# A change to a kernel

A Trainium2 kernel in raw Bass. Each change is traced through the code before it is run; then its result is given, and at the end why.

## The inputs

From the reference program:

~~~python
kernel_name = 'mk_xattn_ffn_d1_seqx_r4_08d96b'
~~~

The reference program's inputs, by name, type and shape:

~~~text
x: float32 [16, 256, 256]
ctx_1024: float32 [16, 256, 256]
L0_xattn_w_q: float32 [256, 256]
L0_xattn_w_k: float32 [256, 256]
L0_xattn_w_v: float32 [256, 256]
L0_xattn_w_o: float32 [256, 256]
L0_ffn_q_node_w: float32 [15, 256]
L0_ffn_q_node_b: float32 [15]
L0_ffn_q_w1: float32 [16, 256, 64]
L0_ffn_q_b1: float32 [16, 64]
L0_ffn_q_w2: float32 [16, 64, 256]
L0_ffn_q_b2: float32 [16, 256]
L0_ffn_k_node_w: float32 [15, 256]
L0_ffn_k_node_b: float32 [15]
L0_ffn_k_w1: float32 [16, 256, 64]
L0_ffn_k_b1: float32 [16, 64]
L0_ffn_k_w2: float32 [16, 64, 256]
L0_ffn_k_b2: float32 [16, 256]
L0_ffn_v_node_w: float32 [15, 256]
L0_ffn_v_node_b: float32 [15]
L0_ffn_v_w1: float32 [16, 256, 64]
L0_ffn_v_b1: float32 [16, 64]
L0_ffn_v_w2: float32 [16, 64, 256]
L0_ffn_v_b2: float32 [16, 256]
~~~

## The kernel

This version passes the check below. Parts that the changes do not touch are left out, as marked.

~~~python
from contextlib import ExitStack
import concourse.bass as bass
import numpy as np
from concourse import mybir
FP, BF, FR, I32 = mybir.dt.float32, mybir.dt.bfloat16, mybir.dt.float32r, mybir.dt.int32
ALU, ACT, AX = mybir.AluOpType, mybir.ActivationFunctionType, mybir.AxisListType
P = 128
NB, S, D = 16, 256, 256
T = S // P
C = D // P
NH = 16
DK = D // NH
# ... lines 13 to 15 left out
TREES, LEAVES, NODES, HID = 3, 16, 15, 64
# ... lines 17 to 19 left out
BLOCKS = (NTOK - LEAVES) // RUN + LEAVES
# ... lines 21 to 30 left out
PAIRS = NH // 2
# ... lines 32 to 35 left out
RING = 3
SLOTS = 0, 1, 2, 4, 5, 6
# ... lines 38 to 43 left out
XB = 8
QB = XB // 2
AHEAD = 2
TABLE2 = 3, 7
PAIRB = BLOCKS // 2
QUADB = BLOCKS // 4
W2, B1 = C * HID, C * HID + D
WROW = B1 + 1
def build(nc, x, ctxT, wqT, wkT, wvT, woT, nodeT, nodeb, leafw1, leafw2, out):
    ctx = ExitStack()
    scope = ExitStack()
    with ctx:
        def sb(name, shape, dt=FP, at=ctx):
            return at.enter_context(nc.sbuf_tensor(name, shape, dt))
        def sem(name):
            return ctx.enter_context(nc.semaphore(name))
        def sems(name, n=2):
            return [sem(f"{name}{i}") for i in range(n)]
# ... lines 62 to 65 left out
        ident = sb("ident", [P, P])
# ... lines 67 to 108 left out
        vp = [at(f"vp{i}", [P, T, NH, 32]) for i in range(2)]
# ... lines 110 to 117 left out
        x1 = [at(f"x1{i}", [P, T, D]) for i in range(2)]
        xn2T = at("xn2T", [P, C * S])
        st1, st2 = at("st1", [P, T, 6]), at("st2", [P, T, 6])
        mv1, mv2 = at("mv1", [P, T, 2]), at("mv2", [P, T, 2])
# ... lines 122 to 124 left out
        g2 = at("g2", [P, T * TREES, NODES, 2])
        l2, l3 = at("l2", [P, T * TREES, 4]), at("l3", [P, T * TREES, 8])
        oh = [at(f"oh{i}", [P, T * TREES * LEAVES], BF) for i in range(2)]
        xn2s = [at(f"xn2s{i}", [P, T, D]) for i in range(RING)]
        b2raw, zero = at("b2raw", [P, TREES, D]), at("zero", [P, 3 * D])
        scope.close()
        tables = sb("tables", [P, 2 * LEAVES * WROW])
        wl = [wl0[:]] + [tables[:, t * LEAVES * WROW:(t + 1) * LEAVES * WROW].rearrange("p (l n) -> p l n", l=LEAVES)
                         for t in range(2)]
        wb1 = [sb(f"wb1{i}", [P, 2, W2]) for i in range(UP)]
        wb2 = [sb(f"wb2{i}", [P, WROW - W2]) for i in range(UP)]
        xb = [sb(f"xb{i}", [P, 4, D]) for i in range(QB)]
        xbT = [sb(f"xbT{i}", [P, C, 4, P]) for i in range(2)]
        hT = [sb(f"hT{i}", [P, 2, P]) for i in range(2)]
        yb = [sb(f"yb{i}", [P, 4, D]) for i in range(QB)]
        q_all, k_all = (sb(n, [P, NB, T * D]) for n in ("q_all", "k_all"))
        carved = [0]
        def carve(n, *shape):
            first = carved[0]
            carved[0] += n
            assert carved[0] <= 2 * LEAVES * WROW
            part = tables[:, first:first + n]
            return part.rearrange("p (t d) -> p t d", t=shape[0]) if shape else part
        vr = [carve(T * D, T) for _ in range(U)]
        qT, kT = ([carve(C * S) for _ in range(2)] for _ in "qk")
        pr = [carve(T * S, T) for _ in range(2)]
        prT = [carve(T * S, T) for _ in range(2)]
        m2, mb2, sum2, rsum2 = ([carve(T) for _ in range(2)] for _ in range(4))
        x1r = [carve(T * D, T) for _ in range(U)]
        res = [carve(T * D, T) for _ in range(U)]
        consts, weights, vp_ones = sem("consts"), sem("weights"), sem("vp_ones")
# ... lines 156 to 162 stand in the diff
         g_step, lvl2, lvl3, oh_sb, rank_ps, alloc, alloc_const) = (
            sem(n) for n in
            ("stats1 aggr1 var1 rstd1 xn_done xnT_ps xnT_sb q_ps qh_sb ql_sb k_ps kh_sb kl_sb "
             "v_ps v_sb s_ps max_sb mT_ps mh_sb ml_sb st_ps exp_sb pv_ps nd_sb ndT_ps rden_sb a_sb aT_ps aT_sb "
             "wo_ps x1_sb stats2 aggr2 var2 rstd2 xn2_sb xn2T_ps xn2T_sb node_ps sc_sb "
             "g_step lvl2 lvl3 oh_sb rank_ps alloc alloc_const").split())
        stacked = [sems(f"stacked_r{r}_") for r in range(4)]
        unloaded = sems("unloaded")
        passed = sem("passed")
        m_row, k_factor, q_factor = sem("m_row"), sem("k_factor"), sem("q_factor")
        k_rows, q_rows = sems("k_rows"), sems("q_rows")
        x1_out = sems("x1_out")
        owned_sb, leafcol_sb, leafdiag_sb, leaf_ps, leaves = (
            sem(n) for n in "owned_sb leafcol_sb leafdiag_sb leaf_ps leaves".split())
        scat = [sems(f"scat{t}_", RING) for t in range(TREES)]
        (xbT_ps, xbT_sb, h_ps, h_sb, y_ps, y_sb, w_cp, b2_zero, b2_in, b2_hi, b2_lo, b2_sb, pmod_sb, sel_sb2) = (
            sem(n) for n in ("xbT_ps xbT_sb h_ps h_sb y_ps y_sb w_cp b2_zero b2_in b2_hi b2_lo b2_sb pmod_sb "
                             "sel_sb2").split())
        xb_in, y_out = sems("xb_in", QB), sems("y_out", QB)
        xb_first = sem("xb_first")
        q_in, k_in, k_late = sem("q_in"), sem("k_in"), sems("k_late", NB - KB)
        v_in = sems("v_in", U)
        (tq_ps, qT_sb, tk_ps, kT_sb, s2_ps, m2_sb, mb2_sb, e2_sb, rs2_sb, pT_ps, pT_sb, o_ps,
         res_sb) = (sem(n) for n in ("tq_ps qT_sb tk_ps kT_sb s2_ps m2_sb mb2_sb e2_sb rs2_sb "
                                     "pT_ps pT_sb o_ps res_sb").split())
        x1r_in, r_out = sems("x1r_in", U), sems("r_out", U)
        def ge(eng, semaphore, value):
            if not isinstance(value, int) or value > 0:
                eng.wait_ge(semaphore, value)
        def apart(eng):
            eng.sem_inc(passed)
        def pipeline(step):
            for b in range(NB + 3):
                step(b, b // 2, b % 2)
        def zero_from(b):
            return 3 * (b + 2) if b <= 4 else 18 + 2 * (b - 4)
        def by_page(ap):
            return ap.rearrange("(s g) d -> s g d", g=BLOCKS)
        def al(m, k):
# ... lines 202 to 207 stand in the diff
            return S_BANKS if PAIRS * b + p >= PAIRS * (NB - 2) + 5 and p % 2 == 1 else ST_BANKS
        def has(b, k):
            return 0 <= b + k < NB
        def upto(b, k):
            return min(b + k + 1, NB)
        def ge_edge(eng, semaphore, b, k):
# ... lines 214 to 220 stand in the diff
        @block.sync
        def _(sp):
            def load_x(b, s):
                ge(sp, xn_done, T * (b - 1))
                sp.dma_start(xt[s][:], x[bass.ds(b * S, S), :].rearrange("(t p) d -> p t d", p=P)).then_inc(x_in[s], 16)
            def load_c(b, s):
                ge(sp, v_ps, b - 1)
                sp.dma_start(ct[s][:], ctxT[bass.ds(b * D, D), :].rearrange("(c p) k -> p c k", p=P)).then_inc(c_in[s], 16)
            def load_xr(b, s):
                ge(sp, x1_sb, b - 1)
                sp.dma_start(xr[s][:], x[bass.ds(b * S, S), :].rearrange("(t p) d -> p t d", p=P)).then_inc(xr_in[s], 16)
            def landed(n):
                return 16 * STACKS * n
            def unload(b, n, s, m):
                hi, lo, hi_sem, lo_sem = ((q_hi, q_lo, qh_sb, ql_sb), (k_hi, k_lo, kh_sb, kl_sb))[m]
                if m == 0:
                    for r in range(4):
                        ge(sp, stacked[r][s], landed(n))
                sp.wait_ge(hi_sem, b + 1)
                sp.wait_ge(lo_sem, b + 1)
                for r, part in enumerate((hi, lo, hi) if m == 0 else (hi, lo)):
                    sp.dma_start(parts_dram[s][m, :, r].rearrange("c p k -> p c k"), part[s][:].bitcast(FP)).then_inc(unloaded[s], 16)
            def stack(b, s, r, ms=(0, 1)):
                ge(sp, st_ps, PAIRS * (b - 2) + 2 * r + 2)
                c, par = r // HQ, r % HQ
                hs = slice(4 * r, 4 * r + 4)
                for m, full in enumerate((q4, k4)):
                    src = parts_dram[s][m, c].rearrange("r (d e n) k -> e (r d) (n k)", e=HQ, n=4)[par]
                    if m in ms:
                        for x in range(2):
                            first = x * DK if m == 0 else 0
                            sp.dma_start(full[s][2 * DK * x:2 * DK * (x + 1), hs, :].bitcast(FP).rearrange("p h k -> p (h k)"),
# ... lines 253 to 265 stand in the diff
                for half in (0, HID):
                    sp.dma_start(wl[t][half:half + HID, ls, W2:WROW], leafw2[t, 0:HID, ls, :]).then_inc(wt_late[t], 16)
            def first_weights(k):
                ls = slice(k * LEAVES // FIRST, (k + 1) * LEAVES // FIRST)
                sp.dma_start(wl0[:, ls, 0:W2], leafw1[0, :, ls, :]).then_inc(wt_late[0], 16)
                for half in (0, HID):
                    sp.dma_start(wl0[half:half + HID, ls, W2:WROW], leafw2[0, 0:HID, ls, :]).then_inc(wt_late[0], 16)
                if k == 0:
                    sp.wait_ge(b2_zero, 1)
                    for row in range(0, P, 32):
                        sp.dma_start(b2raw[row:row + LEAVES, :, :],
                                     leafw2[:, HID, :, 0:D].rearrange("t l d -> l t d")).then_inc(b2_in, 16)
            def step(b, n, u):
                if b == NB - 1:
                    sp.wait_ge(ml_sb, b + 1)
                    sp.wait_ge(st_ps, PAIRS * (b - 1))
                    sp.dma_start(q4[u][KN + 1:KM, :, :].bitcast(FP), m_lo[0:NH, :].bitcast(FP)).then_inc(m_row, 16)
                if has(b, 3):
                    load_x(b + 3, 1 - u)
                if has(b, 1):
                    stack(b + 1, 1 - u, 2)
                if has(b, 1):
# ... lines 288 to 297 stand in the diff
                    ge(sp, x1_sb, b - 1)
                    sp.dma_start(x1_dram[bass.ds((b - 2) * S, S), :].rearrange("(t p) d -> p t d", p=P),
                                 x1[u][:]).then_inc(x1_out[u], 16)
                if has(b, 2):
                    sp.wait_ge(unloaded[u], UNLOADS * (n + 1) + 16 * QP)
                    unload(b + 2, n + 1, u, 1)
                    stack(b + 2, u, 0, ms=(0,))
                    sp.wait_ge(unloaded[u], UNLOADS * (n + 2))
                    stack(b + 2, u, 0, ms=(1,))
                if has(b, 3):
                    load_c(b + 3, 1 - u)
                if has(b, 2):
                    stack(b + 2, u, 1)
                if 0 <= b - 4 < FIRST:
                    first_weights(b - 4)
                if b >= NB - 1:
                    sp.wait_ge(xn_done, T * NB)
                    sp.wait_ge(v_ps, NB)
                    if b <= NB + 1:
# ... lines 317 to 324 stand in the diff
                    load_c(b, b)
                unload(0, 0, 0, 1)
                load_x(2, 0)
                sp.wait_ge(unloaded[0], 16 * KP)
                for r in range(4):
                    stack(0, 0, r, ms=(1,))
                unload(0, 0, 0, 0)
                sp.wait_ge(unloaded[0], UNLOADS)
                for r in range(2):
                    stack(0, 0, r, ms=(0,))
                unload(1, 0, 1, 1)
                for r in range(2, 4):
                    stack(0, 0, r, ms=(0,))
                sp.wait_ge(unloaded[1], 16 * KP)
                unload(1, 0, 1, 0)
                for r in range(2):
                    stack(1, 1, r, ms=(1,))
                load_c(2, 0)
                sp.wait_ge(unloaded[1], UNLOADS)
                for r in range(2):
                    stack(1, 1, r, ms=(0,))
                sp.wait_ge(consts, NCONST)
                for b in (-2, -1):
                    zero_pages(b)
            ramp()
            pipeline(step)
            for s in range(2):
                sp.wait_ge(x1_out[s], 16 * (NB // 2))
# ... lines 353 to 358 stand in the diff
                    sp.dma_start(xb[0][:, 0:2, :], rows[:, 0:2, :]).then_inc(xb_first, 16)
                    sp.dma_start(xb[0][:, 2:4, :], rows[:, 2:4, :]).then_inc(xb_in[0], 16)
                else:
                    sp.dma_start(xb[q % QB][:], rows).then_inc(xb_in[q % QB], 16)
# ... lines 363 to 378 stand in the diff
                    load_quad(q + QB + AHEAD)
                store_quad(q)
                if q in TABLE2:
                    load_table(2, 2 + TABLE2.index(q))
            def rows(ap, b):
                return ap[bass.ds(b * S, S), :].rearrange("(t p) d -> p t d", p=P)
            def load_x1r(i, u):
                b = i * U + u
                ge(sp, res_sb, T * (b - U + 1))
                sp.dma_start(x1r[u][:], rows(x1_dram, b)).then_inc(x1r_in[u], 16)
            def store_final(i, u):
                b = i * U + u
                sp.wait_ge(res_sb, T * (b + 1))
                sp.dma_start(rows(out, b), res[u][:]).then_inc(r_out[u], 16)
            sp.wait_ge(y_sb, TREES * QUADB)
            for u in range(U):
                load_x1r(0, u)
            for i in range(1, NB // U):
                for u in range(U):
                    store_final(i - 1, u)
                    load_x1r(i, u)
            for u in range(U):
                store_final(NB // U - 1, u)
            for u in range(U):
                sp.wait_ge(r_out[u], 16 * (NB // U))
        @block.tensor
        def _(pe):
            mm = nc.tensor.matmul
            def project(ps, w, actT):
                for o in range(C):
                    for c in range(C):
# ... lines 410 to 412 left out
            def scores(b, n, u, j):
# ... lines 414 to 418 left out
                ge(pe, max_sb, PAIRS * (b + 1) + j)
# ... lines 420 to 424 left out
            def scores_T(b, u, p):
                if p == 0:
                    pe.wait_ge(m_row, 32 * (b + 1))
                turn = PAIRS * b + p
                ge(pe, exp_sb, turn if turn < PAIRS * (NB - 2) + 5 else turn - 1)
# ... lines 430 to 434 left out
            def weigh(b, u, r):
                c, par = r // HQ, r % HQ
                pe.wait_ge(exp_sb, PAIRS * b + 2 * r + 2)
# ... lines 438 to 441 left out
                for kt in range(T):
                    for g in range(4):
                        t = 4 * r + g
                        last = mm(W_BANKS[par][32 * g:32 * g + 32, c * S + kt * P:c * S + S],
                                  vp[u][:, kt, t, :],
                                  pt[:, t, 0:S] if kt == 0 else pt[:, t, S:S + P],
                                  start=(kt == 0), stop=(kt == 1))
                last.then_inc(pv_ps, 1)
            def rows_of(b, par):
                pe.wait_ge(nd_sb, HQ * (b - 1) + par + 1)
                for t in range(T):
                    for c in range(C):
                        last = nc.tensor.transpose(W_BANKS[par][:, (t * C + c) * P:(t * C + c) * P + P],
                                                   nd[par][:, c * S + t * P:c * S + t * P + P], ident[:])
# ... lines 456 to 466 left out
            def maxima_T(b, u):
                pe.wait_ge(max_sb, PAIRS * (b + 1))
                ge(pe, xnT_sb, upto(b, 2))
                ge_edge(pe, sc_sb, b, -3)
                for t in range(T):
                    last = nc.tensor.transpose(G6[0:NH, t * P:t * P + P], mneg[u][:, t, :], ident[:])
# ... lines 473 to 476 left out
            def step(b, n, u):
                for j in range(PAIRS):
# ... lines 479 to 484 left out
                    if j < LAG and has(b, -1):
                        scores_T(b - 1, 1 - u, j + PAIRS - LAG)
                    if j == 3 + lag(b) and has(b, 0):
                        weigh(b, u, 0)
                    if j == 0 and b >= NB:
                        rank(b, u)
                        if b > NB:
                            warm(IDLE[2 if b == NB + 1 else 5])
                    if j in (0, 2) and has(b, -1) and not (j == 0 and b == NB - 1):
                        weigh(b - 1, 1 - u, j // 2 + 1)
                    if j == 0 and has(b, 0) and b < NB - 1:
                        maxima_T(b, u)
                    if j == 0 and b == NB - 1:
                        weigh(b - 1, 1 - u, 1)
                    if j == 1 and has(b, 2):
                        pe.wait_ge(xnT_sb, b + 3)
                        ge(pe, x1_sb, upto(b, -2))
                        ge_edge(pe, v_sb, b, 0)
                        ge_edge(pe, kl_sb, b, 1)
                        project(G7, wq, lambda c: xnT[:, c * S:c * S + S]).then_inc(q_ps, 1)
                    if j == 2 and has(b, -3) and b < NB:
                        rank(b, u)
                    if j == 3 and has(b, 2):
                        pe.wait_ge(c_in[u], 16 * (n + 2))
                        pe.wait_ge(qh_sb, b + 3)
                        pe.wait_ge(ql_sb, b + 3)
                        project(G7, wk, lambda c: ct[u][:, c, :]).then_inc(k_ps, 1)
                    if j == 3 and has(b, -1):
                        weigh(b - 1, 1 - u, 3)
                    if j == 4 and has(b, -1):
                        rows_of(b, 0)
                    if j == 4 and has(b, -2):
                        pe.wait_ge(xn2_sb, T * (b - 1))
                        if has(b, -3):
                            pe.wait_ge(alloc, al(b - 3, 3))
                        ge_edge(pe, ml_sb, b, 0)
# ... lines 521 to 527 stand in the diff
                    if j == 5 and has(b, -1):
                        rows_of(b, 1)
                        if b == NB:
                            warm(IDLE[0])
                    if j == 5 and has(b, 1):
                        pe.wait_ge(c_in[1 - u], 16 * (n + 1 + u))
                        pe.wait_ge(kh_sb, upto(b, 2))
                        pe.wait_ge(kl_sb, upto(b, 2))
                        ge_edge(pe, x1_sb, b, -2)
                        for t in range(T):
                            for c in range(C):
                                last = mm(G7[:, t * D:t * D + D], ct[1 - u][:, c, t * P:t * P + P], wv[:, c, :],
                                          start=(c == 0), stop=(c == C - 1))
                        last.then_inc(v_ps, 1)
                    if j == 6 and has(b, -1):
                        pe.wait_ge(a_sb, HQ * b)
                        for t in range(T):
                            for c in range(C):
                                last = nc.tensor.transpose(W_BANKS[1][:, c * S + t * P:c * S + t * P + P],
                                                           arow[:, t, c * P:c * P + P], ident[:])
                        last.then_inc(aT_ps, 1)
                    if j == 6 and has(b, -2):
                        pe.wait_ge(xn2T_sb, b - 1)
                        for t in range(T):
                            for c in range(C):
                                last = mm(G6[:, t * 64:t * 64 + TREES * NODES], xn2T[:, c * S + t * P:c * S + t * P + P],
                                          ndT[:, c, :], start=(c == 0), stop=(c == C - 1))
                        last.then_inc(node_ps, 1)
                        if b == NB + 1:
                            warm(IDLE[4])
                    if j == 7 and has(b, 0) and b < NB - 1:
                        scores_T(b, u, 4)
                    if j == 7 and has(b, -1):
# ... lines 561 to 568 left out
                        if b == NB:
                            warm(IDLE[1])
                    if j == 7 and has(b, 3):
# ... lines 572 to 575 left out
                        for t in range(T):
                            for c in range(C):
                                last = nc.tensor.transpose(G6[:, c * S + t * P:c * S + t * P + P],
                                                           xn[1 - u][:, t, c * P:c * P + P], ident[:])
# ... lines 580 to 593 left out
            def transpose_in(b):
                pe.wait_ge(xn_done, T * (b + 1))
                ge(pe, xnT_sb, b)
                for t in range(T):
                    for c in range(C):
                        last = nc.tensor.transpose(G6[:, c * S + t * P:c * S + t * P + P],
                                                   xn[b % 2][:, t, c * P:c * P + P], ident[:])
                last.then_inc(xnT_ps, 1)
            def ramp():
# ... lines 603 to 631 left out
                for j in range(PAIRS):
# ... lines 633 to 642 left out
            warm(IDLE[6])
            Q = TREES * QUADB
            def block_T(q):
                w = q % QB
                if q == 0:
                    pe.wait_ge(xb_first, 16)
                else:
                    pe.wait_ge(xb_in[w], 16 * (q // QB + 1))
                ge(pe, xbT_sb, q)
                for m in range(4):
                    if q == 0 and m == 2:
                        pe.wait_ge(xb_in[0], 16)
                    for c in range(C):
                        last = nc.tensor.transpose(banks[c][:, m * P:m * P + P], xb[w][:, m, c * P:c * P + P], ident[:])
                last.then_inc(xbT_ps, 1)
            def block_h(q):
# ... lines 659 to 667 left out
                last.then_inc(h_ps, 1)
            def block_out(q):
# ... lines 670 to 674 left out
                for r in range(2):
# ... lines 676 to 679 left out
                    for e in range(2):
                        half, page = slice(e * HID, (e + 1) * HID), 4 * q + 2 * e + r
                        last = mm(pairs[2 + q % 2][:, e, r * D:r * D + D], sel[half, page:page + 1].to_broadcast([HID, P]),
                                  b2t[half, q // QUADB, :], start=False, stop=True)
                last.then_inc(y_ps, 1)
# ... lines 685 to 694 left out
            def transposes(i, u):
# ... lines 696 to 701 left out
                for ps, src, done, free in ((banks[0], q_all, tq_ps, qT_sb), (banks[1], k_all, tk_ps, kT_sb)):
                    ge(pe, free, b)
                    for t in range(T):
                        for c in range(C):
                            last = nc.tensor.transpose(ps[:, c * S + t * P:c * S + t * P + P],
                                                       src[:, b, t * D + c * P:t * D + c * P + P], ident[:])
                    last.then_inc(done, 1)
# ... lines 709 to 718 left out
            def probs_T(i, u):
# ... lines 720 to 722 left out
                for qt in range(T):
                    for kt in range(T):
                        last = nc.tensor.transpose(banks[4 + w][:, kt * S + qt * P:kt * S + qt * P + P],
                                                   pr[w][:, qt, kt * P:kt * P + P], ident[:])
# ... lines 727 to 753 left out
        def _(act):
            def exps(b, p):
                act.wait_ge(st_ps, PAIRS * b + p + 1)
                if p % 2 == 0:
                    ge(act, pv_ps, 4 * (b - 1) + p // 2 + 1)
                nc.scalar.activation(pt[:, 2 * p:2 * p + 2, :], st_banks(b, p)[:, :, 0:S + P], ACT.Exp,
                                     scale=SC).then_inc(exp_sb, 1)
            def weighed(b, par):
                act.wait_ge(pv_ps, 4 * (b - 1) + 3 + par)
                ge(act, ndT_ps, HQ * (b - 2) + par + 1)
                nc.scalar.copy(nd[par][:], W_BANKS[par][:]).then_inc(nd_sb, 1)
            def step(b, n, u):
                for j in range(PAIRS):
# ... lines 767 to 791 left out
                    if j == 6 and has(b, 1):
                        act.wait_ge(v_ps, b + 2)
                        ge(act, pv_ps, 4 * b)
                        nc.scalar.copy(vp[1 - u][:].rearrange("p t h c -> p (t h) c")[:, :, 0:DK],
# ... lines 796 to 798 left out
                    if j < LAG and has(b, -1) and not (j == 1 and b == NB - 1):
                        exps(b - 1, j + PAIRS - LAG)
                    if j == 1 and has(b, 0):
                        act.wait_ge(mh_sb, b + 1)
                        ge(act, st_ps, PAIRS * (b - 1))
# ... lines 804 to 808 left out
                        else:
                            exps(b - 1, j + PAIRS - LAG)
# ... lines 811 to 815 left out
            def high(part, ps, ready, count, done):
                act.wait_ge(ready, count)
                nc.scalar.copy(part[:].rearrange("p c k -> p (c k)"), ps[:]).then_inc(done, 1)
            def ramp():
# ... lines 820 to 832 left out
                nc.scalar.copy(vp[0][:].rearrange("p t h c -> p (t h) c")[:, :, 0:DK],
# ... lines 834 to 836 left out
            def copy_xT(q):
                act.wait_ge(xbT_ps, q + 1)
                ge(act, h_ps, q - 1)
                nc.scalar.copy(xbT[q % 2][:].rearrange("p c m k -> p c (m k)"), pairs[0][:]).then_inc(xbT_sb, 1)
            def relu(q):
                act.wait_ge(h_ps, q + 1)
                ge(act, y_ps, q - 1)
# ... lines 844 to 846 left out
            def copy_y(q):
                act.wait_ge(y_ps, q + 1)
                ge(act, y_out[q % QB], 16 * (q // QB))
                nc.scalar.copy(yb[q % QB][:].rearrange("p (e r) d -> p e (r d)", e=2), pairs[2 + q % 2][:]).then_inc(y_sb, 1)
            Q = TREES * QUADB
# ... lines 852 to 887 left out
        def _(v):
# ... lines 889 to 919 left out
            def residual(b, n, u):
# ... lines 921 to 924 left out
                nc.vector.tensor_tensor(x1[u][:].rearrange("p t d -> p (t d)"), G7[:],
# ... lines 926 to 932 left out
            def residual_stats(b, u):
                v.wait_ge(x1_sb, b - 1)
                for t in range(T):
                    nc.vector.bn_stats(st2[:, t, :], x1[u][:, t, :]).then_inc(stats2, 1)
                v.wait_ge(stats2, T * (b - 1))
                ge(v, rstd2, b - 2)
                apart(v)
                for t in range(T):
                    nc.vector.bn_aggr(mv2[:, t, :], st2[:, t, :]).then_inc(aggr2, 1)
            def step(b, n, u):
                for j in range(PAIRS):
                    if j == 0 and b == NB - 1:
                        max_rows(b)
                    if j == 0 and has(b, -2):
                        residual(b, n, u)
                    if j == 6 and b == NB:
                        for part in (5, 6):
                            allocate(b - 3, part)
                    if j == 7 and has(b, -2):
                        tree(b, n, u)
                    if has(b, 1):
                        v.wait_ge(s_ps, PAIRS * (b + 1) + j + 1)
                        if j == 0:
                            ge(v, mT_ps, b)
                        for t, cols in ((1, slice(0, S)), (0, slice(S, S + P))):
                            last = nc.vector.tensor_reduce(mneg[1 - u][:, t, 2 * j:2 * j + 2], S_BANKS[:, :, cols],
                                                           axis=AX.X, op=ALU.max, negate=True)
                        last.then_inc(max_sb, 1)
                    if j == 0 and has(b, -2):
                        residual_stats(b, u)
                    if j == 0 and has(b, 0) and b < NB - 1:
                        max_rows(b)
                    if j == 0 and b >= NB:
                        for part in (3, 4):
                            allocate(b - 3, part)
                    if j == 2 and has(b, 2):
                        low_part(b, u, q_hi, q_lo, qh_sb, ql_sb)
# ... lines 970 to 980 stand in the diff
                    if j == 5 and has(b, 3):
                        norm_out(b + 3, 1 - u)
                    if j == 3 and has(b, -3) and b < NB:
                        allocate(b - 3, 3)
                    if j == 3 and has(b, 3):
                        norm_in(b + 3, n + 1 + u, 1 - u)
                    if j == 3 and has(b, -3) and b < NB:
                        allocate(b - 3, 4)
                    if j in (5, 6) and has(b, -3) and b < NB:
                        allocate(b - 3, j)
                    if j == 2 and b > NB:
                        for part in (5, 6):
                            allocate(b - 3, part)
                    if b == NB - 1 and j in (1, 2, 5):
                        output_bias((1, 2, 5).index(j))
                    if j == 4 and has(b, 2):
                        low_part(b, u, k_hi, k_lo, kh_sb, kl_sb)
                    if j == 4 and has(b, -1):
                        divide(b, 0)
            def output_bias(t):
                if t == 0:
                    v.wait_ge(b2_in, 16 * 4)
                    v.wait_ge(v_ps, NB)
                    nc.vector.tensor_scalar(pmod_i[:], pgno_i[:], 5, None, ALU.logical_shift_right).then_inc(pmod_sb, 1)
                    v.wait_ge(pmod_sb, 1)
                    nc.vector.scalar_tensor_tensor(pmod[:], pmod_i[:], -32.0, pgno[:], ALU.mult, ALU.add).then_inc(pmod_sb, 1)
                nc.vector.tensor_copy(b2t[:, t, :], b2raw[:, t, :]).then_inc(b2_hi, 1)
                v.wait_ge(b2_hi, t + 1)
                ge(v, b2_sb, 2 * (t - 1))
                nc.vector.tensor_tensor(wv[:, t % 2, :], b2raw[:, t, :], b2t[:, t, :].bitcast(FP), ALU.subtract).then_inc(b2_lo, 1)
                v.wait_ge(b2_lo, t + 1)
                for row in (32, 96):
                    nc.vector.tensor_copy(b2t[row:row + 32, t, :], wv[row:row + 32, t % 2, :]).then_inc(b2_sb, 1)
            def tree(b, n, u):
# ... lines 1015 to 1024 left out
                for lvl, (dst, done) in enumerate(((l2[:], lvl2), (l3[:], lvl3),
                                                   (oh[u][:].rearrange("p (r l) -> p r l", l=LEAVES), oh_sb))):
                    m = 2 << lvl
                    if done is oh_sb:
# ... lines 1029 to 1031 left out
                    nc.vector.tensor_tensor(dst.rearrange("p r (m e) -> p r m e", e=2),
                                            src.unsqueeze(3).to_broadcast([P, R, m, 2]),
                                            g2[:, :, m - 1:2 * m - 1, :], ALU.mult).then_inc(done, 1)
                    if done is not oh_sb:
                        v.wait_ge(done, b - 1)
# ... lines 1037 to 1111 left out
            def ramp():
# ... lines 1113 to 1124 left out
                for j in range(PAIRS):
# ... lines 1126 to 1137 left out
            for r in range(TREES):
                nc.vector.tensor_scalar(leafdiag[:, r, :], ident[:, 0:BLOCKS], leafcol[:, r:r + 1], None,
# ... lines 1140 to 1145 left out
            def take_weights(tree, i, u):
# ... lines 1147 to 1149 left out
                if r == 0:
                    ge(v, y_ps, i * QB + q - UP // 2 + 1)
                for e in range(2):
                    half, page = slice(e * HID, (e + 1) * HID), 4 * q + 2 * e + r
                    leaf = v.snap(leaf_of[page], min_val=0, max_val=LEAVES - 1)
                    here = wl[tree][:, bass.ds(leaf, 1), :].rearrange("p o n -> p (o n)")
# ... lines 1156 to 1159 left out
            for tree in range(TREES):
                v.wait_ge(wt_late[tree], 48 * (FIRST if tree == 0 else PIECES))
                for u in range(XB):
                    take_weights(tree, tree * K, u)
                with v.Fori(tree * K + 1, (tree + 1) * K) as i:
                    for u in range(XB):
                        take_weights(tree, i, u)
# ... lines 1167 to 1211 left out
        def _(gp):
            pool = nc.gpsimd
            pool.memset(ident[:], 0.0).then_inc(ident_ok, 1)
            pool.memset(onesb[:], 1.0).then_inc(ones_ok, 1)
            pool.memset(mhalf[:], -0.5).then_inc(ident_ok, 1)
            gp.wait_ge(ident_ok, 2)
            pool.affine_select(out=ident[:], in_=ident[:], compare_op=ALU.not_equal, fill=1.0, base=0,
# ... lines 1219 to 1222 left out
            def factors_k():
                for h in range(T):
                    pool.memset(half(kw, h), K_FACTOR[h][WIDE - 1]).then_inc(k_factor, 1)
                gp.wait_ge(k_factor, 2)
                for i in (2, 1):
# ... lines 1228 to 1231 left out
                    gp.wait_ge(k_factor, 8 - 2 * i)
# ... lines 1233 to 1235 left out
                gp.wait_ge(k_factor, 7)
                pool.affine_select(out=kw, in_=kw, compare_op=ALU.is_ge, fill=1.0, base=KN - 1,
                                   pattern=[[0, S]], channel_multiplier=-1).then_inc(k_factor, 1)
            def factors_q():
                pool.memset(qw, 0.0).then_inc(q_factor, 1)
                for i in range(WIDE):
                    gp.wait_ge(q_factor, 1 + 2 * i)
                    for h in range(T):
                        pool.affine_select(out=half(qw, h), in_=half(qw, h), compare_op=ALU.not_equal, fill=Q_FACTOR[h][i],
                                           base=WIDE * KS - i, pattern=[[1, P]], channel_multiplier=-WIDE
                                           ).then_inc(q_factor, 1)
            factors_k()
            def late_consts():
                for tile, value in ((cnt[0], 0.0), (pages[0], 0), (ends[0], 0.0), (shift[0], 0.0), (owner, 0.0), (smask, 1.0)):
                    pool.memset(tile[:], value).then_inc(alloc_const, 1)
                pool.iota(pgno_i[:], pattern=[[0, 1]], base=0, channel_multiplier=1).then_inc(alloc_const, 1)
                pool.iota(lidx_i[:], pattern=[[0, TREES], [1, LEAVES]], base=0, channel_multiplier=0).then_inc(alloc_const, 1)
                gp.wait_ge(alloc_const, 8)
                pool.memset(smask[:].rearrange("p (r l) -> p r l", l=LEAVES)[:, :, 0:1], 0.0).then_inc(alloc_const, 1)
                pool.tensor_copy(pgno[:], pgno_i[:]).then_inc(alloc_const, 1)
                pool.tensor_copy(lidx[:], lidx_i[:]).then_inc(alloc_const, 1)
                gp.wait_ge(alloc_const, 11)
                pool.memset(b2raw[:], 0.0).then_inc(b2_zero, 1)
                gp.wait_ge(b2_zero, 1)
            def rsqrt(b, aggr, mv, ve, var_sem, rs, rstd_sem, prev_read):
                gp.wait_ge(aggr, T * (b + 1))
                ge(gp, *prev_read)
                apart(gp)
                pool.tensor_scalar(ve[:], mv[:, :, 1], EPS, None, ALU.add).then_inc(var_sem, 1)
                gp.wait_ge(var_sem, b + 1)
                pool.tensor_tensor(rs[:], ve[:], mhalf[:], ALU.pow).then_inc(rstd_sem, 1)
# ... lines 1267 to 1299 stand in the diff
                for s in range(2):
                    pool.memset(vp[s][:], 1.0).then_inc(vp_ones, 1)
                rsqrt(1, aggr1, mv1, ve1, var1, rs1, rstd1, (xn_done, T))
                pool.memset(trib[:], 1.0).then_inc(consts, 1)
                pool.memset(zero[:], 0.0).then_inc(consts, 1)
                gp.wait_ge(consts, 2)
                pool.affine_select(out=trib[:], in_=trib[:], compare_op=ALU.is_gt, fill=0.0, base=0,
                                   pattern=[[1, P]], channel_multiplier=-1).then_inc(consts, 1)
                rsqrt(2, aggr1, mv1, ve1, var1, rs1, rstd1, (xn_done, 2 * T))
                gp.wait_ge(consts, 3)
                gp.wait_ge(vp_ones, 2)
                gp.wait_ge(rstd1, 3)
                gp.wait_ge(q_factor, 7)
                gp.wait_ge(k_factor, 8)
                pool.tensor_copy(k4[1][KS:P, :, :], kf.unsqueeze(1).to_broadcast([P - KS, NH, S])
                                 ).then_inc(k_rows[1], 1)
                pool.tensor_copy(q4[1][KS:P, :, :], qf.unsqueeze(1).to_broadcast([P - KS, NH, S])
                                 ).then_inc(q_rows[1], 1)
                gp.wait_ge(k_rows[1], 1)
                gp.wait_ge(q_rows[1], 1)
# ... lines 1320 to 1325 stand in the diff
                m = t * TREES + tree
                gp.indirect_dma_start(rows_all[:, t // T, (t % T) * D:(t % T) * D + D], None, ys_dram[tree],
                                      bass.IndirectOffsetOnAxis(ap=place[:, m:m + 1], axis=0)).then_inc(done, 16)
            for tree, rows_all, done, count in ((0, q_all, q_in, NB * T), (1, k_all, k_in, KB * T)):
                for s in range(QB):
                    gp.wait_ge(y_out[s], 16 * (tree + 1) * QUADB // QB)
                for t in range(count):
                    gp.wait_ge(y_ps, (tree + 1) * QUADB + t * (QUADB - 2) // count)
                    gather_row(tree, t, rows_all, done)
            for s in range(QB):
                gp.wait_ge(y_out[s], 16 * TREES * QUADB // QB)
            def gather(i, u):
                b = i * U + u
                ge(gp, o_ps, b - U + 1)
                gp.wait_ge(tq_ps, b + 1)
                ge(gp, v_in[u], 32 * i)
                for t in range(T):
                    m = (b * T + t) * TREES + TREES - 1
                    gp.indirect_dma_start(vr[u][:, t, :], None, ys_dram[TREES - 1],
                                          bass.IndirectOffsetOnAxis(ap=place[:, m:m + 1], axis=0)
                                          ).then_inc(v_in[u], 16)
            for i in range(NB // U):
                for u in range(U):
                    gather(i, u)
                    b = i * U + u - U
                    if 0 <= b < NB - KB:
                        for t in range(T):
                            gather_row(1, (KB + b) * T + t, k_all, k_late[b])
def kernel(**a):
    import concourse.bacc as bacc
    from concourse.bass_utils import run_bass_kernel_spmd as run
# ... lines 1357 to 1382 left out
~~~

## The check

Each version is built for the chip and then run in the instruction-level simulator with its race detector on. The run must end, and the outputs must be finite and agree with the reference within bounds. A version can fail by a data race, a semaphore race, a deadlock, NaN or inf, wrong values, a read of memory that it has not written, or a refusal by the build. The simulator fills memory that was never written with NaN and refuses most reads of bytes that still belong to an earlier tile.

## Change 1, to the kernel above

~~~diff
--- before.py
+++ after.py
@@ -156,7 +156,7 @@
         ident_ok, ones_ok, wq_in, wk_in = (sem(n) for n in "ident_ok ones_ok wq_in wk_in".split())
         wt_late = sems("wt_late", TREES)
         x_in, c_in, xr_in = sems("x_in"), sems("c_in"), sems("xr_in")
-        zeroed_first, zeroed = sem("zeroed_first"), sems("zeroed")
+        zeroed_first, zeroed, zeroed_last = sem("zeroed_first"), sems("zeroed"), sem("zeroed_last")
         (stats1, aggr1, var1, rstd1, xn_done, xnT_ps, xnT_sb, q_ps, qh_sb, ql_sb, k_ps, kh_sb, kl_sb,
          v_ps, v_sb, s_ps, max_sb, mT_ps, mh_sb, ml_sb, st_ps, exp_sb, pv_ps, nd_sb, ndT_ps, rden_sb, a_sb, aT_ps, aT_sb,
          wo_ps, x1_sb, stats2, aggr2, var2, rstd2, xn2_sb, xn2T_ps, xn2T_sb, node_ps, sc_sb,
@@ -202,6 +202,10 @@
             return NAL * m + k
         def scattered(eng, tree, m):
             eng.wait_ge(scat[tree][m % RING], 16 * T * (m // RING + 1))
+        def xn2_rows(m):
+            if m < NB - 1:
+                return xn2s[m % RING]
+            return vp[0][:].rearrange("p t h c -> p (t h c)")[:, 0:T * D].rearrange("p (t d) -> p t d", t=T)
         def lag(b):
             return LAG + 1 if b < NB - 1 else LAG
         def st_banks(b, p):
@@ -214,7 +218,7 @@
             ge(eng, semaphore, upto(b, k))
         NCONST = 3
         WARM, FILL, FILL_K, FILL_X = 36, 6, 24, 8
-        IDLE = 14, 24, 30, 8, 16, 70, 24
+        IDLE = 14, 24, 30, 8, 16, 70, 90
         NALC = 11
         S_BANKS, ST_BANKS, W_BANKS, G6, G7 = pairs[0], pairs[1], banks[4:6], banks[6], banks[7]
         block = ctx.enter_context(nc.Block())
@@ -253,13 +257,10 @@
                                          src[first:first + 2 * DK, :]).then_inc(stacked[r][s], 16)
             def zero_pages(b):
                 k = 3 if b <= 3 else 2
-                done = zeroed_first if b <= 3 else zeroed[b % 2]
+                done = zeroed_first if b <= 3 else zeroed_last if b >= NB else zeroed[b % 2]
                 for tree in range(TREES):
                     sp.dma_start(by_page(xs_dram[tree])[:, zero_from(b):zero_from(b + 1), :],
                                  zero[:, 0:k * D].rearrange("p (r d) -> p r d", d=D)).then_inc(done, 16)
-            def zero_after(b):
-                sp.wait_ge(zeroed[b % 2], 16 * TREES * ((b - 4) // 2))
-                zero_pages(b)
             def load_table(t, k):
                 ls = slice(k * LEAVES // PIECES, (k + 1) * LEAVES // PIECES)
                 sp.dma_start(wl[t][:, ls, 0:W2], leafw1[t, :, ls, :]).then_inc(wt_late[t], 16)
@@ -288,10 +289,11 @@
                     stack(b + 1, 1 - u, 3)
                 if has(b, 2):
                     unload(b + 2, n + 1, u, 0)
-                if b <= NB:
+                if b < NB:
                     zero_pages(b)
-                if b == NB + 1:
-                    zero_after(b + 1)
+                if b == NB - 1:
+                    for late in (NB, NB + 1, NB + 2):
+                        zero_pages(late)
                 if has(b, -1):
                     load_xr(b - 1, 1 - u)
                 if has(b, -2):
@@ -317,8 +319,6 @@
                         sp.wait_ge(st_ps, PAIRS * (NB - 1))
                         for k in range(2):
                             load_table(1 if b <= NB else 2, (b - NB + 1) % 2 * 2 + k)
-                    if b == NB:
-                        zero_after(b + 1)
             def ramp():
                 for b in range(2):
                     load_x(b, b)
@@ -353,6 +353,9 @@
             def quad_rows(ap, q):
                 return by_page(ap)[:, 4 * q:4 * q + 4, :]
             def load_quad(q):
+                if q % QUADB == 0:
+                    for m in range(NB - RING, NB):
+                        scattered(sp, q // QUADB, m)
                 ge(sp, xbT_ps, q - QB + 1)
                 rows = quad_rows(xs_dram[q // QUADB], q % QUADB)
                 if q == 0:
@@ -363,16 +366,10 @@
             def store_quad(q):
                 sp.wait_ge(y_sb, q + 1)
                 sp.dma_start(quad_rows(ys_dram[q // QUADB], q % QUADB), yb[q % QB][:]).then_inc(y_out[q % QB], 16)
-            sp.wait_ge(zeroed[0], 16 * TREES * 8)
-            sp.wait_ge(zeroed[1], 16 * TREES * 7)
-            for m in range(NB - RING, NB):
-                scattered(sp, 0, m)
-            for q in range(QB):
-                load_quad(q)
-            for tree in range(1, TREES):
-                for m in range(NB - RING, NB):
-                    scattered(sp, tree, m)
-            for q in range(QB, QB + AHEAD):
+            sp.wait_ge(zeroed[0], 16 * TREES * 6)
+            sp.wait_ge(zeroed[1], 16 * TREES * 6)
+            sp.wait_ge(zeroed_last, 16 * TREES * 3)
+            for q in range(QB + AHEAD):
                 load_quad(q)
             for q in range(TREES * QUADB):
                 if q + QB + AHEAD < TREES * QUADB:
@@ -521,7 +518,7 @@
                         for t in range(T):
                             for c in range(C):
                                 last = nc.tensor.transpose(G6[:, c * S + t * P:c * S + t * P + P],
-                                                           xn2s[(b - 2) % RING][:, t, c * P:c * P + P], ident[:])
+                                                           xn2_rows(b - 2)[:, t, c * P:c * P + P], ident[:])
                         last.then_inc(xn2T_ps, 1)
                         if b == NB + 1:
                             warm(IDLE[3])
@@ -970,11 +967,13 @@
                     if j == 2 and has(b, -2):
                         v.wait_ge(rstd2, b - 1)
                         ge(v, xn2T_ps, b - 3)
-                        if b - 2 >= RING:
+                        if b - 2 == NB - 1:
+                            v.wait_ge(pv_ps, 4 * (NB - 1))
+                        elif b - 2 >= RING:
                             for r in range(TREES):
                                 scattered(v, r, b - 2 - RING)
                         for t in range(T):
-                            nc.vector.tensor_scalar(xn2s[(b - 2) % RING][:, t, :], x1[u][:, t, :], mv2[:, t, 0:1],
+                            nc.vector.tensor_scalar(xn2_rows(b - 2)[:, t, :], x1[u][:, t, :], mv2[:, t, 0:1],
                                                     rs2[:, t:t + 1], ALU.subtract, ALU.mult).then_inc(xn2_sb, 1)
                     if j == 5 and has(b, -1):
                         divide(b, 1)
@@ -1267,33 +1266,31 @@
             def scatter(m, tree, ts=range(T)):
                 if m == 0:
                     gp.wait_ge(zeroed_first, 16 * TREES * 6)
+                elif m + 3 >= NB:
+                    gp.wait_ge(zeroed_last, 16 * TREES * 3)
                 else:
                     gp.wait_ge(zeroed[(m + 3) % 2], 16 * TREES * ((m + 1) // 2))
                 gp.wait_ge(alloc, al(m, NAL))
                 for t in ts:
                     k = (m * T + t) * TREES + tree
                     gp.indirect_dma_start(xs_dram[tree], bass.IndirectOffsetOnAxis(ap=place[:, k:k + 1], axis=0),
-                                          xn2s[m % RING][:, t, :], None).then_inc(scat[tree][m % RING], 16)
+                                          xn2_rows(m)[:, t, :], None).then_inc(scat[tree][m % RING], 16)
             def step(b, n, u):
                 for j in range(PAIRS):
                     if j in SLOTS and has(b, -4) and b < NB - 1:
                         gp.wait_ge(exp_sb, PAIRS * (b - 1) + j + (LAG + 2 if j < LAG else LAG + 1))
                         scatter(b - 4, SLOTS.index(j) // T, (SLOTS.index(j) % T,))
+                    if j in SLOTS and b == NB - 1:
+                        gp.wait_ge(exp_sb, PAIRS * b - 1 + SLOTS.index(j))
+                        scatter(b - 4, SLOTS.index(j) // T, (SLOTS.index(j) % T,))
                     if j == 1 and has(b, -2):
                         rsqrt(b - 2, aggr2, mv2, ve2, var2, rs2, rstd2, (xn2_sb, T * (b - 2)))
                     if j == 2 and b >= NB:
-                        for m, tree in LAST_SCATTERS[b - NB]:
-                            scatter(m, tree)
+                        scatter(b - 3, 0)
                     if j == 4 and has(b, 3):
                         rsqrt(b + 3, aggr1, mv1, ve1, var1, rs1, rstd1, (xn_done, T * (b + 3)))
-                    if j == 6 and b == NB - 1:
-                        for tree in range(TREES):
-                            scatter(b - 4, tree)
-                        for tree in range(TREES - 1):
-                            scatter(b - 3, tree)
-            LAST_SCATTERS = (((NB - 4, 2), (NB - 3, 0)),
-                             ((NB - 3, 1), (NB - 3, 2), (NB - 2, 0), (NB - 2, 1)),
-                             ((NB - 1, 0), (NB - 2, 2), (NB - 1, 1), (NB - 1, 2)))
+                    if j == 7 and b == NB - 1:
+                        scatter(b - 3, 0)
             def ramp():
                 rsqrt(0, aggr1, mv1, ve1, var1, rs1, rstd1, (xn_done, 0))
                 factors_q()
@@ -1320,6 +1317,19 @@
                 late_consts()
             ramp()
             pipeline(step)
+            late = [(m, tree, t) for tree in range(1, TREES) for m in range(NB - RING - 1, NB) for t in range(T)]
+            for n, (m, tree, t) in enumerate(late):
+                q, third = 2 * n // 3, 2 * n % 3
+                if third == 0:
+                    gp.wait_ge(xbT_ps, q + 2)
+                elif third == 1:
+                    gp.wait_ge(h_ps, q + 1)
+                else:
+                    gp.wait_ge(y_ps, q + 1)
+                scatter(m, tree, (t,))
+            for tree in range(1, TREES):
+                for m in range(NB - RING, NB):
+                    scattered(gp, tree, m)
             for s in range(2):
                 gp.wait_ge(x1_out[s], 16 * (NB // 2))
             def gather_row(tree, t, rows_all, done):
~~~

### Trace

**1. Hunks in order.**
- New semaphore `zeroed_last`.
- New `xn2_rows(m)`: `xn2s[m % RING]`, but for m = 15 the first T*D columns of `vp[0]`.
- `IDLE[6]` goes from 24 to 90.
- `zero_pages` increments `zeroed_last` for b >= 16. `zero_after` is gone, and pages 16, 17, 18 are zeroed at SP step 15.
- `load_quad` waits for a tree's scatters at its first quad. The up-front waits of SP on all trees are gone.
- The PE transpose and the Vector write use `xn2_rows`. For m = 15 the Vector wait becomes `pv_ps` 60.
- Pool: new scatter schedule. Trees 1 and 2 of m = 12..15 are scattered in the feed-forward phase, followed by waits on `scat`.

**2. Zero counts.** `zeroed_first` covers b = -2..3, six calls, as `16 * TREES * 6` asks. `zeroed[0]` gets b = 4,6,...,14 and `zeroed[1]` gets b = 5,...,15: six calls each, 288, matching the two SP waits. `zeroed_last` gets three calls, 144. Scatter m = 11 waits `zeroed[0]` >= 48*6 = 288; m = 12 waits `zeroed[1]` >= 48*6 = 288; m >= 13 waits the full 144. DMAs in flight on one semaphore may fill each other's counts, as the Trainium skill says under "Why a DMA increments its semaphore by 16 and not by 1". The late waits ask for totals, so no partial sum meets them. That also settles the removed `zero_after`: its same-parity sharing no longer exists. Every wait below the total is for an earlier page, and its code is unchanged.

**3. Page range.** `zero_from(18)` = 18 + 2*14 = 46 and `zero_from(19)` = 48, so the end is 48 pages: BLOCKS 48, QUADB 12. Zeroing 16..18 earlier touches only pages from 42 up. Before, m waited for the zeroing of m+3; m = 12 still has b = 15 behind it.

**4. Can the new Pool waits at step 15 deadlock?** `PAIRS * b - 1 + SLOTS.index(j)` gives 119, 120, 121, 122, 123, 124 at j = 0,1,2,4,5,6. `rsqrt(13)` at j = 1 follows the wait for 120, which is the last exponential of block 14. The printed weigh slots (r = 3 needs exp p = 7 at j = 3) fit LAG = 3, so PE issues `scores_T(14, 7)` at j = 2. On PE before it stand only `maxima_T(15, u)`, weighs of block 14 and scores; none needs `rstd2` of 13. Vector stalls at its j = 2 on `rstd2`, but its `max_rows(15)` stands at j = 0. Some ACT lines are left out. Later, 121 needs `scores_T(15, 0)` at PE j = 3, and 124 needs pair 3 at j = 6. PE j = 4 waits `xn2_sb` 28, from Vector j = 2 after `rsqrt(13)`, already issued. No cycle in the printed lines.

**5. Tail of the pipeline.** Pool step 15, j = 7: `scatter(12, 0)` needs `alloc` of 12, whose last parts Vector runs at step 15, j = 5 and 6. Step 16, j = 2: `scatter(13, 0)` waits for parts 5, 6 at Vector step 16, j = 6. Vector reaches that with `rsqrt(14)`, done at Pool step 16, j = 1. Step 17: `rsqrt(15)` at j = 1, then Vector writes xn2 and allocates 5 and 6 at j = 2, then `scatter(14, 0)`. Step 18 does 15. Each chain ends.

**6. Ring slots.** m = 12, 13, 14 hold `xn2s` 0, 1, 2. Vector overwrites slot 2 for m = 14 after all three trees of m = 11, whose scatters Pool issues in step 15. m = 9 and m = 10 are likewise waited at b = 14 and 15. Would m = 15 overwrite slot 0 while m = 12 is unscattered? `xn2_rows(15)` returns `vp[0]`, so slot 0 stays untouched.

**7. `vp[0]` itself.** It has 2*16*32 = 1024 fp32 per partition; the view takes 512 and splits into 2 x 256. The last reader of `vp[0]` is block 14 (`vp[u]`, u = 0). `v.wait_ge(pv_ps, 4 * (NB - 1))` = 60 covers its four weighs; block 15 reads `vp[1]`. The last ACT copy, at b = 14, writes `vp[1]`. PE reads the rows after `xn2_sb` 32. Contents and order are right, and the operands are ordinary SBUF fp32.

**8. Overlay question.** `vp` and `xn2s` lie in the scope closed before `tables`, `wb1`, `xb`, `xbT`, `hT`, `yb`, `q_all` and `k_all` are placed. Do late scatters read bytes that phase two overwrites? For `xn2s`: formerly SP waited only for tree 0 before quads 0..3, while trees 1 and 2 could still be reading `xn2s`. `xb`, and the `xbT`, `hT` and `yb` slots used by quads 0 and 1, therefore could not overlap it race-free. It stands near the scope's end, so `q_all`/`k_all` or beyond fits. Those are written by `gather_row`, which now follows `scattered(gp, tree, m)` for trees 1, 2; tree 0 was awaited by SP before quad 0, upstream of `y_out`.

**9. Same for `vp[0]`.** Its offset depends on left-out lines 67 to 108. Table 1 loads at step 15 after `st_ps` 120, which does not order `weigh(14, ..., 3)`, so table 1 cannot cover `vp[0]`. Whether `xb`, `yb`, `wb` or the second half of table 2 does is not shown. Phase-two space before `q_all` is 49280 + 16384 + 8192 + 2048 + 16384 = 92288 B plus the weight slots. The q4/k4 stacks alone (4 x 16384 B), the hi/lo parts, inputs and weights approach that size, so an offset beyond is plausible but unproven.

**10. Late scatter schedule.** There are 16 entries. n = 0: `xbT_ps` 2; n = 1: `y_ps` 1; n = 2: `h_ps` 2; n = 7: q = 4, `y_ps` 5 (the last of tree 1); n = 15: q = 10, `xbT_ps` 12. SP meets `load_quad(12)` at q = 6, after loading quads through 11 and storing through 5; `y_ps` 5 needs neither quad 12 nor the store of 6. `load_quad(24)` is met at q = 18; `xbT_ps` 12 needs quads to 11 only. No cycle.

**11. Scat totals.** Slot 0 takes m = 0,3,6,9,12,15: 6*32 = 192, and `scattered(.., 15)` waits 192, so m = 12 is included. Slots 1 and 2 end at 160 = 32*5. Each load of a tree follows the complete counts of that tree. The gathers' `y_out` waits are kept.

**12. Weighing.** The printed counts, ring slots and queue orders close. The riskiest access is the late scatter reading `vp[0]` beside phase-two writes. `scattered(gp, tree, m)` closes it for `q_all`/`k_all`, provided its hidden offset lies there. A data race by overlay is the main remaining possibility; a pass is the forecast.

Verdict before the run: it passes the check (chance of passing: 71 in 100).

### Result

The version passed the check. It also gave the right result on a Trainium2 chip.

## Why change 1 passed

A near version failed with a semaphore race:

~~~text
SemaphoreRace: SP (I-809) increments semaphore 117:zeroed0 from 288 to 304 and is not ordered after Pool (I-12221)'s wait for it >= 288, which can be met by SP (I-796) (incremented it to 256), SP (I-797) (incremented it to 272), SP (I-798) (incremented it to 288) and also by SP (I-797) (incremented it to 272), SP (I-798) (incremented it to 288) and this update: on hardware the wait may pass after either.
~~~

From that version to this one:

~~~diff
--- before.py
+++ after.py
@@ -258,5 +258,5 @@
             def zero_pages(b):
                 k = 3 if b <= 3 else 2
-                done = zeroed_first if b <= 3 else zeroed_last if b > NB else zeroed[b % 2]
+                done = zeroed_first if b <= 3 else zeroed_last if b >= NB else zeroed[b % 2]
                 for tree in range(TREES):
                     sp.dma_start(by_page(xs_dram[tree])[:, zero_from(b):zero_from(b + 1), :],
@@ -367,7 +367,7 @@
                 sp.wait_ge(y_sb, q + 1)
                 sp.dma_start(quad_rows(ys_dram[q // QUADB], q % QUADB), yb[q % QB][:]).then_inc(y_out[q % QB], 16)
-            sp.wait_ge(zeroed[0], 16 * TREES * 7)
+            sp.wait_ge(zeroed[0], 16 * TREES * 6)
             sp.wait_ge(zeroed[1], 16 * TREES * 6)
-            sp.wait_ge(zeroed_last, 16 * TREES * 2)
+            sp.wait_ge(zeroed_last, 16 * TREES * 3)
             for q in range(QB + AHEAD):
                 load_quad(q)
@@ -1267,6 +1267,6 @@
                 if m == 0:
                     gp.wait_ge(zeroed_first, 16 * TREES * 6)
-                elif m + 3 > NB:
-                    gp.wait_ge(zeroed_last, 16 * TREES * 2)
+                elif m + 3 >= NB:
+                    gp.wait_ge(zeroed_last, 16 * TREES * 3)
                 else:
                     gp.wait_ge(zeroed[(m + 3) % 2], 16 * TREES * ((m + 1) // 2))
~~~

The easiest place to break is at step 15, where SP issues `for late in (NB, NB + 1, NB + 2): zero_pages(late)` with no wait on Pool in between. In that step Pool scatters m = 11 and waits `zeroed[0]` >= 16 * 3 * 6 = 288.

In the near version `zeroed_last if b > NB` sent page 16 to `zeroed[0]`. That semaphore then had seven calls (b = 4, 6, ..., 14, 16), 336 in all, so 288 was not its total. The message shows the result: I-796 to I-798 bring it to 288 (likely page 14), and I-809 takes it to 304 (likely the first DMA of page 16). The wait could be met with I-809's increment in place of I-796's, so page 14 need not have landed.

`zeroed_last if b >= NB` moves page 16 away. `zeroed[0]` and `zeroed[1]` now end at 6 calls = 288 and `zeroed_last` at 3 calls = 144. The waits for m = 11 and m = 12 ask for 288 and those for m >= 13 ask for 144, all totals, so no later increment can stand in.

The rule is printed in the message. The Trainium skill's DMA page gives its ground: DMAs in flight on one semaphore fill each other's counts.

The trace in hindsight. The forecast was right. Step 2 decided it: it counted six, six and three calls and held that the late waits "ask for totals", exactly what the near version broke. Part of step 9 proved false.

Steps 8 and 9 rested on left-out placement lines and guessed that `vp[0]` lies beyond the early phase-two buffers. Step 9 says that table 1 loads at step 15, but `(b - NB + 1) % 2 * 2 + k` loads its second half at step 16, behind the wait for `x1_sb` 15, which needs all weighs of block 14; its argument rules out the first half only. Its list of open covers also omits the first half of table 2, which SP loads at step 17. The simulator pass shows no overlay race in this build, but not the offset. Step 3's 48 blocks and step 4's LAG = 3 were inferred, not printed. The run settles that no deadlock arose from the Pool waits of step 4 or the late schedule of step 10; the chip run also gave the right result.

To carry over. When DMA increments are moved earlier in a queue, list for each semaphore every increment that can be in flight at each wait. A wait below the total is safe only if each increment that it does not count is ordered after it or after the increments that it counts.
